# A change to a kernel

A Trainium2 kernel in raw Bass. Each change is traced through the code before it is run; then its result is given, and at the end why.

## The inputs

From the reference program:

~~~python
kernel_name = 'mk_cond_resid_d2_seqx_r4_0ec575'
~~~

The reference program's inputs, by name, type and shape:

~~~text
x: float32 [64, 64, 1024]
itok_B_8_3872: int32 [64]
itok_B_0_7: int32 [64]
L0_cond_log_dt: float32 [64]
L0_cond_C: float32 [64, 64, 2]
L0_cond_log_A_real: float32 [64, 64]
L0_cond_A_imag: float32 [64, 64]
L0_cond_D: float32 [64]
L1_cond_W: float32 [1024, 1024]
L1_cond_Wr: float32 [8, 1024]
L1_cond_A: float32 [8, 16, 1024]
L1_cond_B: float32 [8, 1024, 16]
~~~

## The kernel

This version passes the check below. Parts that the changes do not touch are left out, as marked.

~~~python
import math
from contextlib import ExitStack
from functools import partial
import concourse.bass as bass
from concourse import mybir
F32 = mybir.dt.float32
F32R = mybir.dt.float32r
I32 = mybir.dt.int32
U32 = mybir.dt.uint32
ALU = mybir.AluOpType
ACT = mybir.ActivationFunctionType
P = 128
SEQS, HEADS, LEN = 64, 64, 1024
MODES = 64
CH = LEN // P
# ... lines 16 to 26 left out
POWERS = SPAN + 1
CARRIED = CH - 1
EVENS, ODDS = slice(0, CARRIED, 2), slice(1, CARRIED - 1, 2)
KPITCH = 2 * P
DUO = 4
DUOS = HEADS // DUO
SQUARE, HALF = 32, LEN // 2
MAGIC = 1.5 * 2.0 ** 23
LN2_HI, LN2_LO = 0.693359375, -2.12194440054690583e-4
TWO_PI = 6.283185
def cond_resid_kernel(nc, x, lengths, languages, log_dt, C, log_A_real, A_imag, D, W, Wr, A, B, out):
# ... lines 38 to 40 left out
    with ExitStack() as ctx:
# ... lines 42 to 56 left out
        xt = [sb(f"xt{s}", [P, CH, P]) for s in range(2)]
        u_hi = [sb(f"u_hi{s}", [P, CH, P], F32R) for s in range(2)]
        u_lo = [sb(f"u_lo{s}", [P, CH, P], F32R) for s in range(2)]
# ... lines 60 to 65 left out
        state = sb("state", [P, 2, CARRIED, SEQS])
        swapped = sb("swapped", [P, 2, CARRIED - 1, SEQS])
        s_hi = sb("s_hi", [P, 2, CARRIED, SEQS], F32R)
        s_lo = sb("s_lo", [P, 2, CARRIED, SEQS], F32R)
# ... lines 70 to 77 left out
        warm = sb("warm", [P, 1])
        ratio = sb("ratio", [P, 1])
        half_sum = sb("half_sum", [P, 1])
        weight = sb("weight", [P, 2])
# ... lines 82 to 87 left out
        turn = sb("turn", [P, DUO, POWERS])
        angle = sb("angle", [P, DUO, POWERS])
# ... lines 90 to 100 left out
        toe_rows_back = [bass.AP(t[:, :, :].tensor, P - 1, [[2 * P, P], [P, 2], [-1, P]]) for t in toe]
        pick = sb("pick", [P, 2, 2])
        DT_RE, TURNS, CC_RE, CC_IM, A_RE, AA_RE, A_IM, AA_IM = range(8)
        tab = sb("tab", [P, 8, HEADS])
        gen_tab = sb("gen_tab", [P, 4, DUO])
        second_tab = sb("second_tab", [P, 2])
        scan_tab = sb("scan_tab", [P, 4, DUO])
        pos = sb("pos", [P, POWERS])
        phase = sb("phase", [P, 4])
# ... lines 110 to 124 left out
        dt_re, turns = par[:, 0, 0:MODES], par[:, 1, 0:MODES]
# ... lines 126 to 143 left out
        px = pb("px", [P, CH, P])
        pc = pb("pc", [P, 2, CH, SEQS])
        pmg = pb("pmg", [P, 4, 512])
        pm = pmg[:, 0:3, :]
# ... lines 148 to 158 left out
        W_, A_, WR_, B_ = range(4)
# ... lines 160 to 173 left out
        rows_in = [sem(f"rows_in{s}") for s in range(2)]
        toe_in = [sem(f"toe_in{s}") for s in range(2)]
        result_dma = [sem(f"result_dma{s}") for s in range(2)]
        px_full = sem("px_full")
        xt_ready, uhi_ready, ulo_ready = sem("xt_ready"), sem("uhi_ready"), sem("ulo_ready")
# ... lines 179 to 182 left out
        shi_ready, slo_ready = sem("shi_ready"), sem("slo_ready")
# ... lines 184 to 188 left out
        wt_full, whi_ready, wlo_ready = sem("wt_full"), sem("whi_ready"), sem("wlo_ready")
# ... lines 190 to 193 left out
        par_act, par_dve = sem("par_act"), sem("par_dve")
        prm_full, prm_ready = sem("prm_full"), sem("prm_ready")
        far_step, far_waved, far_magged, chunk_ready = sem("far_step"), sem("far_waved"), sem("far_magged"), sem("chunk_ready")
        gen_staged, scan_staged = sem("gen_staged"), sem("scan_staged")
        turn_ready, mag_ready = sem("turn_ready"), sem("mag_ready")
        angle_step, angle_ready = sem("angle_step"), sem("angle_ready")
        sin_ready, z_ready = sem("sin_ready"), sem("z_ready")
# ... lines 201 to 203 left out
        z_swapped, z2_ready = sem("z_swapped"), sem("z2_ready")
        k_ready, k_stored = sem("k_ready"), sem("k_stored")
        pad_stored = sem("pad_stored")
# ... lines 207 to 213 stand in the diff
        SCAN = 8
        SWAPS = 3
        DT_STEPS = 16
        A_STEPS = 24
        CC_STEPS = 48
        @block.sync
        def _(sp):
# ... lines 221 to 224 left out
            def load_rows(b, m):
                i, s = 2 * b + m, m % 2
                for h in range(2):
                    sp.dma_start(rows[s][h * SEQS:(h + 1) * SEQS, :],
                                 bass.AP(x.tensor, (2 * i + h) * LEN, [[HEADS * LEN, SEQS], [1, LEN]])
                                 ).then_inc(rows_in[s], 16)
            def load_blocks(b, m):
                i, s = 2 * b + m, m % 2
                for k in range(P // SQUARE):
                    for d in range(SEQS // SQUARE):
                        sp.dma_start(
                            rows[s][k * SQUARE:(k + 1) * SQUARE, d * HALF:(d + 1) * HALF].rearrange(
                                "p (n l) -> p n l", l=SQUARE),
                            bass.AP(x.tensor, 2 * i * LEN + k * SQUARE + d * (SQUARE * HEADS * LEN),
                                    [[HEADS * LEN, SQUARE], [P, 2 * CH], [1, SQUARE]])
                        ).then_inc(rows_in[s], 16)
# ... lines 241 to 295 left out
            sp.wait_ge(px_full, 1)
# ... lines 297 to 300 left out
            load_rows(0, 1)
# ... lines 302 to 304 left out
            with nc.allow_non_contiguous_dma(reason="four samples"):
                sp.dma_start(bass.AP(kpad_rows.tensor, P, [[KPITCH, DUO], [1, 1]]), k_first[0:DUO, :]
# ... lines 307 to 314 left out
            sp.wait_ge(px_full, 2)
            load_w(5)
            sp.wait_ge(wt_full, w_tile(0) + 1)
            load_w(4)
# ... lines 319 to 325 stand in the diff
            load_blocks(0, 4)
            sp.wait_ge(pm_free, 6)
# ... lines 328 to 338 left out
            def step(b, m, rows_left=True, first=False):
                if rows_left:
                    sp.wait_ge(xt_ready, 2 * b + m + 3)
                    load_blocks(b, m + 4)
                block_powers(b, m + 3, first)
# ... lines 344 to 350 stand in the diff
                for m in range(2):
                    step(b, m)
# ... lines 353 to 360 left out
                    sp.dma_start(bass.AP(out.tensor, (HEADS - 2 + h) * LEN + c0, [[HEADS * LEN, SEQS], [1, c1 - c0]]),
                                 result[1][h * SEQS:(h + 1) * SEQS, c0:c1]).then_inc(result_dma[1], 16)
# ... lines 363 to 368 stand in the diff
            vec.memset(ident[:, :], 0.0).then_inc(consts, 1)
            pool.wait_ge(consts, 1)
            vec.affine_select(out=ident[:, :], in_=ident[:, :], compare_op=ALU.not_equal, fill=1.0,
                              base=0, pattern=[[-1, P]], channel_multiplier=1).then_inc(ident_ready, 1)
            vec.iota(pos[:, :], [[-1, POWERS]], base=SPAN, channel_multiplier=0,
                     allow_small_or_imprecise_dtypes=True).then_inc(consts, 1)
            vec.iota(sample_no[:, :], [[P, CH]], base=0, channel_multiplier=1,
# ... lines 376 to 381 stand in the diff
            vec.tensor_copy(lang_f[:, :], lang_i[:, :]).then_inc(masks, 1)
            pool.wait_ge(masks, 2)
            for c in range(CH):
                ins = vec.tensor_scalar(valid[:, c, :], len_f[:, :], sample_no[:, c:c + 1], 0.0, ALU.subtract, ALU.max)
# ... lines 386 to 408 stand in the diff
                vec.tensor_copy(gen_tab[:, :, :], tab[:, DT_RE:CC_IM + 1, bass.ds(g * DUO, DUO)]
                                ).then_inc(gen_staged, 1)
            def stage_scan(g):
                vec.tensor_copy(scan_tab[:, :, :], tab[:, A_RE:AA_IM + 1, bass.ds(g * DUO, DUO)]
                                ).then_inc(scan_staged, 1)
            def stage_second(g):
                vec.tensor_copy(second_tab[:, :], tab[:, CC_IM, bass.ds(g * DUO + 2, 2)]).then_inc(second_staged, 1)
# ... lines 416 to 421 stand in the diff
                pool.wait_ge(scan, SCAN * (2 * b + 2))
                stage_scan(b + 1)
                pool.wait_ge(z2_turned, 2 * b + 1)
# ... lines 425 to 439 stand in the diff
                act.wait_ge(wt_full, k + 1)
                turned, hi = tile_views(k, w_hi, bt_hi)
                nc.scalar.activation(hi, turned, ACT.Copy).then_inc(whi_ready, 1)
            def copy_parameters(k, n):
                act.wait_ge(prm_full, n)
                nc.scalar.activation(tab[:, k:k + 2, :], par_psum(k).rearrange("p (k h) -> p k h", k=2), ACT.Copy
                                     ).then_inc(prm_ready, 1)
            def turns_of(g, staged, heads=range(DUO)):
                for h in heads:
                    ins = nc.scalar.activation(turn[:, h, :], pos[:, :], ACT.Identity, bias=phase[:, 0:1],
                                               scale=gen_scalar(TURNS, g, h, staged))
                if heads[-1] == DUO - 1:
                    ins.then_inc(turn_ready, 1)
            def magnitudes(g, staged, reused=False):
                if reused:
                    act.wait_ge(z_ready, g)
                for h in range(DUO):
                    ins = nc.scalar.activation(mag[:, h, :], pos[:, :], ACT.Exp,
                                               scale=gen_scalar(DT_RE, g, h, staged))
                ins.then_inc(mag_ready, 1)
            def waves(g):
                act.wait_ge(angle_ready, g + 1)
                nc.scalar.activation(angle[:, :, :], angle[:, :, :], ACT.Sin, scale=-TWO_PI).then_inc(sin_ready, 1)
            def swap_powers(g, heads=slice(0, DUO)):
                act.wait_ge(z_ready, g + 1)
                for out_half, in_half in (halves, halves[::-1]):
                    ins = nc.scalar.activation(z_swap[out_half, heads, :], Z[in_half, heads, 0:SPAN], ACT.Copy)
                return ins
# ... lines 468 to 479 left out
            def kernel_row(j):
                act.wait_ge(row_full, j + 1)
                nc.scalar.activation(k_row[j][:, :], row_psum[:, j, :], ACT.Copy).then_inc(k_ready, 1)
            def split_rows(b, m, first=False):
                i, s = 2 * b + m, m % 2
                act.wait_ge(px_full, i + 1)
                if not first:
                    act.wait_ge(ylo_ready, i - 1)
                nc.scalar.activation(xt[s][:, :, :], px[:, :, :], ACT.Copy).then_inc(xt_ready, 1)
                if not first:
                    act.wait_ge(conv_done, i - 1)
                nc.scalar.activation(u_hi[s][:, :, :], px[:, :, :], ACT.Copy).then_inc(uhi_ready, 1)
            def split_turned(b, m):
                i, s = 2 * b + m, m % 2
                act.wait_ge(xt_ready, i + 1)
                act.wait_ge(conv_done, i - 1)
                nc.scalar.activation(u_hi[s][:, :, :], xt[s][:, :, :], ACT.Copy).then_inc(uhi_ready, 1)
            def split_toe(b, m, back=toe_back, first=False):
                i, s = 2 * b + m, m % 2
                act.wait_ge(toe_in[s], 16 * (b + m // 2) + 16)
                if not first:
                    act.wait_ge(near_done, i)
                nc.scalar.activation(t_hi[:, :, :], back[s], ACT.Copy).then_inc(thi_ready, 1)
            def split_obs(b, m, first=False):
                i, s = 2 * b + m, m % 2
                act.wait_ge(z_ready, b + m // 2 + 1)
                if not first:
                    act.wait_ge(conv_done, i - 1)
                nc.scalar.activation(zo_hi[s][:, :, :], z_back[s], ACT.Copy, scale=sigma[:, 0:1]
                                     ).then_inc(zhi_ready, 1)
            def split_ctr(b, m):
                act.wait_ge(ct_full, 2 * b + m + 1)
                nc.scalar.activation(c_hi[:, :, :], ct_psum, ACT.Copy).then_inc(chi_ready, 1)
            def split_ct(b, m):
                act.wait_ge(ct_ready, 2 * b + (m - FIRST_BLOCKED + 1))
                nc.scalar.activation(c_hi[:, :, :], ct[:, :, :], ACT.Copy).then_inc(chi_ready, 1)
# ... lines 516 to 519 left out
            def copy_states(b, m, first=False):
                i = 2 * b + m
                act.wait_ge(v_full, i + 1)
                if not first:
                    act.wait_ge(slo_ready, i)
                nc.scalar.activation(state[:, :, EVENS, :], v_psum[:, :, EVENS, :], ACT.Copy).then_inc(evens_ready, 1)
                act.wait_ge(evens_ready, i + 1)
                swap_state(i, slice(0, CARRIED - 1, 2), state).then_inc(v_copied, 1)
            def swap_odd(b, m, n):
                i = 2 * b + m
                act.wait_ge(scan, SCAN * i + 2 * n + 2)
                swap_state(i, slice(2 * n + 1, 2 * n + 2), state).then_inc(swap_ready, 1)
            def split_states(b, m, first=False):
                i = 2 * b + m
                act.wait_ge(scan, SCAN * (i + 1))
                if not first:
                    act.wait_ge(conv_done, i)
                nc.scalar.activation(s_hi[:, :, :, :], state[:, :, :, :], ACT.Copy).then_inc(shi_ready, 1)
            def split_y(b, m):
                s = m % 2
                act.wait_ge(merged, 2 * b + m + 1)
                nc.scalar.activation(y_hi[s][:, :, :], xt[s][:, :, :], ACT.Copy).then_inc(yhi_ready, 1)
            def ratios(b, m):
                act.wait_ge(router, ROUTER * (2 * b + m) + 2)
                nc.scalar.activation(ratio[:, :], top[:, 0:1], ACT.Exp, scale=-1.0, bias=top[:, 1:2]
                                     ).then_inc(ratio_ready, 1)
            def split_gated(b, m):
                act.wait_ge(gt_full, 2 * b + m + 1)
                nc.scalar.activation(gt_hi[:, :], pg[:, 0:P], ACT.Copy).then_inc(gthi_ready, 1)
            def evacuate(b, m, j):
# ... lines 550 to 555 left out
                nc.scalar.activation(result[s][:, c0:c1], pm[:, n, 0:c1 - c0], ACT.Copy).then_inc(pm_free, 1)
# ... lines 557 to 561 left out
                                  result[s][h * SEQS:(h + 1) * SEQS, c0:c1]).then_inc(result_dma[s], 16)
            act.sem_inc(pm_free, 3)
            act.sem_inc(z2_turned, 1)
# ... lines 565 to 591 stand in the diff
            for q in range(2):
                nc.scalar.activation(far_wave[:, q, :, :], far_wave[:, q, :, :], ACT.Sin, scale=-TWO_PI,
                                     bias=phase[:, 2 + q:3 + q]).then_inc(far_waved, 1)
# ... lines 595 to 617 stand in the diff
            weight(6)
            swap_odd(0, 1, 0)
            waves(1)
            weight(7)
            swap_odd(0, 1, 1)
            magnitudes(1, False, reused=True)
            swap_odd(0, 1, 2)
            weight(8)
            split_states(0, 1)
            weight(9)
            swap_powers(1)
            ratios(0, 0)
# ... lines 630 to 636 stand in the diff
            split_obs(0, 2)
            evacuate(0, 0, 0)
            evacuate(0, 0, 1)
            magnitudes(2, False, reused=True)
            split_obs(0, 3)
# ... lines 642 to 662 stand in the diff
                split_toe(b, m + 1)
                evacuate(b, m - 1, 2)
                if rows_left:
                    if m == 1:
                        split_obs(b, m + 2)
                    split_ct(b, m + 2)
                split_states(b, m + 1)
                if rows_left and m == 0:
                    split_obs(b, m + 2)
                if kernels and m == 1:
                    nc.scalar.activation(warm[:, :], phase[:, 0:1], ACT.Exp)
                ratios(b, m)
                if kernels and m == 0:
                    act.wait_ge(gen_staged, b)
                    turns_of(None, True)
                    magnitudes(None, True)
                if kernels and m == 1:
                    swap_powers(b + 2)
                    turn_powers(b + 2, True)
                if rows_left:
                    split_turned(b, m + 2)
# ... lines 684 to 710 left out
        def _(dve):
            n_par = [0]
            def par_step(ins, behind=0):
                n_par[0] += 1
                ins.then_inc(par_dve, 1)
                dve.wait_ge(par_dve, n_par[0] - behind)
# ... lines 717 to 719 left out
            vec.memset(phase[0:MODES, 0:1], 0.25)
            vec.memset(phase[MODES:P, 0:1], 0.0)
            vec.memset(phase[0:MODES, 1:2], 0.0)
            vec.memset(sigma[0:MODES, :], 1.0)
            vec.memset(sigma[MODES:P, :], -1.0)
            vec.memset(phase[MODES:P, 1:2], 0.25).then_inc(tables, 1)
            dve.wait_ge(tables, 1)
# ... lines 727 to 733 stand in the diff
                vec.scalar_tensor_tensor(out=angle[:, :, :], in0=angle[:, :, :], scalar=MAGIC, in1=turn[:, :, :],
                                         op0=ALU.subtract, op1=ALU.subtract).then_inc(angle_ready, 1)
            def powers(g, first=False):
                dve.wait_ge(sin_ready, g + 1)
                dve.wait_ge(mag_ready, g + 1)
                if not first:
                    dve.wait_ge(zlo_ready, 2 * g)
                    dve.wait_ge(z_swapped, g)
                vec.tensor_tensor(Z[:, :, :], angle[:, :, :], mag[:, :, :], ALU.mult).then_inc(z_ready, 1)
            def exact_exp(out, x, n, behind):
                k, q, two_k = ex_k[:, 0:n], ex_q[:, 0:n], ex_2k[:, 0:n]
                yield par_step(vec.tensor_scalar(k, x, 1.0 / math.log(2.0), MAGIC, ALU.mult, ALU.add), behind)
                yield par_step(vec.tensor_scalar(k, k, MAGIC, -126.0, ALU.subtract, ALU.max), behind)
                yield par_step(vec.tensor_scalar(k, k, 127.0, None, ALU.min), behind)
                yield par_step(vec.scalar_tensor_tensor(out=out, in0=k, scalar=-LN2_HI, in1=x,
                                                        op0=ALU.mult, op1=ALU.add), behind)
                yield par_step(vec.scalar_tensor_tensor(out=out, in0=k, scalar=-LN2_LO, in1=out,
                                                        op0=ALU.mult, op1=ALU.add), behind)
# ... lines 752 to 784 left out
            dve.wait_ge(prm_ready, 1)
# ... lines 786 to 789 left out
            ins.then_inc(turn_ready, 1)
            angles(0, more=0)
            dve.wait_ge(par_act, 4)
# ... lines 793 to 809 left out
            powers(0, first=True)
            def far_turns():
                for f in range(2):
                    vec.tensor_scalar(far_turn[:, f, :], tab[:, TURNS, :], float(SPAN << f), None, ALU.mult
                                      ).then_inc(far_step, 1)
            def far_phases():
                dve.wait_ge(far_step, 2)
                for q in range(2):
                    vec.tensor_scalar(far_wave[:, q, :, :], far_turn[:, :, :], phase[:, q:q + 1], MAGIC, ALU.add, ALU.add
                                      ).then_inc(far_step, 1)
                dve.wait_ge(far_step, 4)
                vec.scalar_tensor_tensor(
                    out=far_wave[:, :, :, :].rearrange("p q f h -> p q (f h)"),
                    in0=far_wave[:, :, :, :].rearrange("p q f h -> p q (f h)"), scalar=MAGIC,
                    in1=far_turn[:, :, :].rearrange("p f h -> p (f h)").unsqueeze(1).to_broadcast([P, 2, 2 * HEADS]),
                    op0=ALU.subtract, op1=ALU.subtract).then_inc(far_step, 1)
            def low_weight(k):
                dve.wait_ge(whi_ready, k + 1)
# ... lines 828 to 844 stand in the diff
                    blocks = rows[s][:, d * HALF:(d + 1) * HALF].rearrange("p (h c l) -> p h c l", h=2, l=SQUARE)
                    ins = vec.transpose(turned, blocks)
                ins.then_inc(xt_ready, 1)
            def split_toe(b, m, back=toe_back):
                dve.wait_ge(thi_ready, 2 * b + m + 1)
                vec.tensor_tensor(t_lo[:, :, :], back[m % 2], t_hi[:, :, :].bitcast(F32), ALU.subtract
                                  ).then_inc(tlo_ready, 1)
            def split_obs(b, m):
                s = m % 2
                dve.wait_ge(zhi_ready, 2 * b + m + 1)
                vec.scalar_tensor_tensor(out=zo_lo[s][:, :, :], in0=z_back[s], scalar=sigma[:, 0:1],
                                         in1=zo_hi[s][:, :, :].bitcast(F32), op0=ALU.mult, op1=ALU.subtract
                                         ).then_inc(zlo_ready, 1)
            def split_ctr(b, m, kernel=True):
                i, s = 2 * b + m, m % 2
                dve.wait_ge(chi_ready, i + 1)
                if kernel:
                    vec.reduce_sum(k_col[s][:, :], ct_psum[:, :, 0:MODES], axis=mybir.AxisListType.X).then_inc(k_ready, 1)
                vec.tensor_tensor(c_lo[:, :, :], ct_psum, c_hi[:, :, :].bitcast(F32), ALU.subtract
                                  ).then_inc(clo_ready, 1)
# ... lines 865 to 889 left out
            def turn_first_powers():
                dve.wait_ge(prm_ready, 2)
                dve.wait_ge(z_ready, 1)
# ... lines 893 to 895 left out
            def rotate_first_powers(j):
                if j:
                    dve.wait_ge(z_swapped, 1)
                else:
                    dve.wait_ge(z_half, 2)
                for h in (2 * j, 2 * j + 1):
                    ins = vec.scalar_tensor_tensor(out=Z2[:, h, :], in0=z_swap[:, h, :],
                                                   scalar=gen_scalar(CC_IM, 0, h, False), in1=Z2[:, h, :],
                                                   op0=ALU.mult, op1=ALU.add)
                ins.then_inc((z2_half, z2_ready)[j], 1)
            def scan_states(b, m, staged=True):
                i = 2 * b + m
                start = SCAN * i
                def add(chunks, source, at, name, into=None):
# ... lines 910 to 935 left out
            def split_states(b, m):
                i = 2 * b + m
                dve.wait_ge(shi_ready, i + 1)
                vec.tensor_tensor(s_lo[:, :, :, :], state[:, :, :, :], s_hi[:, :, :, :].bitcast(F32), ALU.subtract
                                  ).then_inc(slo_ready, 1)
            def hold():
                vec.tensor_copy(held[:, :], lang_f[:, :])
            def merge(b, m, behind_conv=hold):
                i, s = 2 * b + m, m % 2
                dve.wait_ge(ulo_ready, i + 1)
                dve.wait_ge(conv_done, i + 1)
                behind_conv()
                for h in range(2):
                    ins = vec.copy_predicated(xt[s][:, :, h * SEQS:(h + 1) * SEQS], valid[:, :, :], pc[:, h, :, :])
                ins.then_inc(merged, 1)
            def split_y(b, m):
                i, s = 2 * b + m, m % 2
                dve.wait_ge(yhi_ready, i + 1)
                vec.tensor_tensor(y_lo[s][:, :, :], xt[s][:, :, :], y_hi[s][:, :, :].bitcast(F32), ALU.subtract
                                  ).then_inc(ylo_ready, 1)
            def route(b, m, behind_logits=hold, behind_top=hold):
# ... lines 957 to 960 left out
                vec.tensor_tensor(logits[:, :], gate[:, L0:L0 + EXPERTS], bias[:, :], ALU.add).then_inc(router, 1)
# ... lines 962 to 973 left out
                vec.reciprocal(weight[:, 0:1], half_sum[:, :]).then_inc(router, 1)
                dve.wait_ge(router, base + 6)
                vec.tensor_tensor(weight[:, 1:2], weight[:, 0:1], ratio[:, :], ALU.mult).then_inc(router, 1)
                vec.tensor_scalar(gate1[:, :], expert_no[:, :], top_no[:, 0:1], weight[:, 0:1],
                                  ALU.is_equal, ALU.mult)
                dve.wait_ge(router, base + 7)
                vec.tensor_scalar(gate2[:, :], expert_no[:, :], top_no[:, 1:2], weight[:, 1:2],
                                  ALU.is_equal, ALU.mult).then_inc(router, 1)
                dve.wait_ge(router, base + 8)
                vec.tensor_tensor(gates[:, :], gate1[:, :], gate2[:, :], ALU.add).then_inc(router, 1)
# ... lines 984 to 987 left out
            def split_gated(b, m):
                dve.wait_ge(gthi_ready, 2 * b + m + 1)
                vec.tensor_tensor(gt_lo[:, :], pg[:, 0:P], gt_hi[:, :].bitcast(F32), ALU.subtract
                                  ).then_inc(gtlo_ready, 1)
# ... lines 992 to 998 stand in the diff
            dve.wait_ge(tables, 2)
            vec.scalar_tensor_tensor(out=k_first[:, :], in0=k_first[:, :], scalar=1.0, in1=d_col[:, :],
                                     op0=ALU.add, op1=ALU.add).then_inc(tables, 1)
# ... lines 1002 to 1004 left out
            for half, q, row in ((halves[0], 0, A_RE), (halves[1], 1, A_RE), (halves[1], 0, A_IM)):
                vec.tensor_tensor(tab[half, row:row + 2, :], far_wave[half, q, :, :], far_mag[half, :, :], ALU.mult)
            vec.scalar_tensor_tensor(out=tab[halves[0], A_IM:A_IM + 2, :], in0=far_wave[halves[0], 1, :, :], scalar=-1.0,
                                     in1=far_mag[halves[0], :, :], op0=ALU.mult, op1=ALU.mult).then_inc(chunk_ready, 1)
            dve.wait_ge(chunk_ready, 1)
            scanning = scan_states(0, 0, staged=False)
            next(scanning)
# ... lines 1012 to 1024 stand in the diff
            merge(0, 0)
            split_y(0, 0)
            low_weight(4)
            low_weight(5)
            scanning = scan_states(0, 1, staged=False)
            next(scanning)
            split_toe(0, 1, toe_rows_back)
            split_obs(0, 1)
            low_weight(6)
            next(scanning)
            low_weight(7)
            next(scanning)
            powers(1)
            next(scanning)
            low_weight(8)
            low_weight(9)
            route(0, 0)
            low_weight(10)
# ... lines 1043 to 1053 stand in the diff
            split_obs(0, 3)
            split_ctr(0, 3)
            next(scanning)
# ... lines 1057 to 1073 stand in the diff
                if rows_left:
                    obs_split = partial(split_obs, b, m + 2)
                    early, late = (obs_split, toe_split) if m else (toe_split, obs_split)
# ... lines 1077 to 1079 left out
                    if kernels and m == 1:
                        powers(b + 2)
                    route(b, m, partial(kernel_column, m + 2), late)
                    turn_rows(b, m + 2)
                else:
                    route(b, m, behind_top=toe_split)
                split_states(b, m + 1)
                if rows_left:
                    split_rows(b, m + 2)
                if kernels and m == 0:
                    angles(b + 2)
                merge(b, m + 1, partial(split_gated, b, m))
# ... lines 1092 to 1096 left out
                if rows_left:
                    dve.wait_ge(scan_staged, b + m // 2 + 1)
                    scanning = scan_states(b, m + 2)
# ... lines 1100 to 1113 left out
        def _(pe):
            pe.wait_ge(ident_ready, 1)
            def turn_weight(k):
                what, place, n = TILE[k]
                loaded, staged = {W_: (w_in[n], w_rows[n]), A_: (a_in, a_rows), WR_: (wr_in, wr_rows),
# ... lines 1119 to 1121 left out
                if before:
                    pe.wait_ge(wlo_ready, before[-1] + 1)
# ... lines 1124 to 1144 left out
            def keep_busy(place, n):
                for _ in range(n):
                    nc.tensor.transpose(place, ident[:, :], ident[:, :])
            def kernel_row(j):
                if j:
                    pe.wait_ge(k_ready, j)
                for h in range(2):
                    ins = nc.tensor.matmul(row_psum[:, j, :], pick[:, h, :], Z2[:, 2 * j + h, :], start=h == 0,
                                           stop=h == 1, skip_group_check=True)
                ins.then_inc(row_full, 1)
# ... lines 1155 to 1159 left out
            def turn_rows(b, m, first=False):
                i, s = 2 * b + m, m % 2
                pe.wait_ge(rows_in[s], 32 * (b + m // 2 + 1))
                if not first:
                    pe.wait_ge(v_copied, i)
                    pe.wait_ge(scan, SCAN * (i - 1) + 1)
                for c in range(CH):
                    ins = nc.tensor.transpose(px[:, c, :], rows[s][:, c * P:(c + 1) * P], ident[:, :])
                ins.then_inc(px_full, 1)
# ... lines 1169 to 1174 left out
            def convolve(b, m, first=False):
                i, s = 2 * b + m, m % 2
                pe.wait_ge(uhi_ready, i + 1)
                pe.wait_ge(ulo_ready, i + 1)
# ... lines 1179 to 1189 left out
                pe.wait_ge(shi_ready, i + 1)
                pe.wait_ge(slo_ready, i + 1)
# ... lines 1192 to 1195 left out
            def control(b, m, alone=False):
# ... lines 1197 to 1200 left out
                pe.wait_ge(uhi_ready, i + 1)
                pe.wait_ge(ulo_ready, i + 1)
# ... lines 1203 to 1221 left out
            def project(b, m, j, c0=0, c1=CH):
# ... lines 1223 to 1234 left out
            def turn_gates(b, m, tables_split=None):
                pe.wait_ge(gated_ready, 2 * b + m + 1)
                if tables_split is not None:
# ... lines 1238 to 1248 left out
            pe.wait_ge(par_dve, A_STEPS)
            turn_parameters(0)
            turn_rows(0, 0, first=True)
            turn_weight(0)
            turn_weight(1)
            pe.wait_ge(par_dve, CC_STEPS)
            pe.wait_ge(prm_ready, 1)
            turn_parameters(CC_RE)
            keep_busy(pm[:, 2, 0:P], 10)
            pe.wait_ge(z2_half, 1)
            pe.wait_ge(prm_ready, 2)
            turn_powers(0, 0, first=True)
            pe.wait_ge(tables, 2)
            kernel_row(0)
            pe.wait_ge(xt_ready, 1)
            control(0, 0)
# ... lines 1265 to 1276 stand in the diff
            control(0, 1)
            wait_y(0, 0)
            pe.wait_ge(wlo_ready, 4)
            project(0, 0, 0, 0, 3)
            turn_weight(6)
            project(0, 0, 0, 3, 6)
            turn_weight(7)
            project(0, 0, 0, 6, 8)
# ... lines 1285 to 1287 left out
            pe.wait_ge(wlo_ready, w_tile(2) + 1)
            project(0, 0, 1, 0, 4)
            turn_weight(9)
            project(0, 0, 1, 4, 8)
            turn_weight(10)
            pe.wait_ge(wlo_ready, 10)
            convolve(0, 1)
            turn_gates(0, 0, 2)
            pe.wait_ge(wlo_ready, WTILES)
            turn_rows(0, 2)
            project(0, 0, 2, 0, 4)
# ... lines 1299 to 1301 left out
            project(0, 0, 2, 4, 7)
            add_loras(0, 0)
            project(0, 0, 2, 7, 8)
            add_lora(BANK_ORDER[2])
            control(0, 2)
# ... lines 1307 to 1320 stand in the diff
                project(b, m, 0)
                project(b, m, 1)
                turn_gates(b, m)
                convolve(b, m + 1)
                if rows_left:
                    control(b, m + 2, alone=True)
                project(b, m, 2, 0, 3)
                add_loras(b, m)
                project(b, m, 2, 3, 8)
# ... lines 1330 to 1337 left out
            project(LOOPS + 1, 1, 0)
            project(LOOPS + 1, 1, 1)
# ... lines 1340 to 1346 left out
def kernel(**inputs):
# ... lines 1348 to 1361 left out
~~~

## The check

Each version is built for the chip and then run in the instruction-level simulator with its race detector on. The run must end, and the outputs must be finite and agree with the reference within bounds. A version can fail by a data race, a semaphore race, a deadlock, NaN or inf, wrong values, a read of memory that it has not written, or a refusal by the build. The simulator fills memory that was never written with NaN and refuses most reads of bytes that still belong to an earlier tile. The race detector takes semaphore waits and drains, with what follows from them, as order. Queue order serves between TensorE's matmuls and transposes, except in the row-tile case below; on another engine it does not order a compute instruction's write after an earlier compute instruction's read, whatever the distance. It also counts as data races, when nothing orders them, two engines on one PSUM bank and 32-partition quadrant, reads included; two matmuls from different row tiles of one tiling mode into one bank and quadrant; and two Pool instructions in which different Q7 cores both read or both write the same 16 partitions, the cores being counted from each operand's start partition. A wait on an engine's compute instruction covers its earlier compute instructions. Most reads of SBUF or PSUM bytes last written under another tensor's name are refused, padding included.

## Change 1, to the kernel above

~~~diff
--- before.py
+++ after.py
@@ -207,7 +207,7 @@
         block = ctx.enter_context(nc.Block())
         LOOPS = PAIRS // 2 - 2
         START = 16
-        TURNED_BY_PE = 64
+        FIRST_LOADS = (64, 32 + 16 * 8)
         BLOCK_LOADS = 16 * 8
         FIRST_BLOCKED = 4
         ROUTER = 9
@@ -319,7 +319,7 @@
             sp.wait_ge(wt_full, w_tile(1) + 1)
             load_rows(0, 2)
             sp.wait_ge(wt_full, w_tile(5) + 1)
-            load_rows(0, 3)
+            load_blocks(0, 3)
             store_kernel(0, 2)
             load_toe(0, 2)
             sp.wait_ge(px_full, 3)
@@ -344,7 +344,7 @@
                 store_result(b, m)
                 store_kernel(b, m + 3)
                 load_toe(b, m + 3)
-            sp.wait_ge(px_full, 4)
+            sp.wait_ge(xt_ready, 4)
             load_blocks(0, 5)
             step(0, 1, rows_left=False, first=True)
             with sp.Fori(1, LOOPS) as b:
@@ -363,6 +363,15 @@
             store_last(0, range(2))
             store_last(1, range(2))
             store_last(2, range(1))
+        def scan_scalar(k, j, h, staged):
+            if staged:
+                n = 2 * (j % 2) + h
+                return scan_tab[:, k - A_RE, n:n + 1]
+            return tab[:, k, 2 * j + h:2 * j + h + 1]
+        def gen_scalar(k, g, h, staged):
+            if staged:
+                return gen_tab[:, k, h:h + 1]
+            return tab[:, k, DUO * g + h:DUO * g + h + 1]
         @block.gpsimd
         def _(pool):
             vec = nc.gpsimd
@@ -376,6 +385,10 @@
                      allow_small_or_imprecise_dtypes=True).then_inc(consts, 1)
             vec.iota(expert_no[:, :], [[1, EXPERTS]], base=0, channel_multiplier=0,
                      allow_small_or_imprecise_dtypes=True).then_inc(consts, 1)
+            pool.wait_ge(uhi_ready, 1)
+            pool.wait_ge(xt_ready, 1)
+            vec.tensor_tensor(u_lo[0][:, :, :], xt[0][:, :, :], u_hi[0][:, :, :].bitcast(F32), ALU.subtract
+                              ).then_inc(ulo_ready, 1)
             pool.wait_ge(small_in, 48)
             pool.wait_ge(consts, 4)
             vec.tensor_copy(len_f[:, :], len_i[:, :]).then_inc(masks, 1)
@@ -386,23 +399,42 @@
             ins.then_inc(masks, 1)
             vec.tensor_scalar(bias[:, :], expert_no[:, :], lang_f[:, :], LANG_BIAS, ALU.is_equal, ALU.mult
                               ).then_inc(masks, 1)
+            def turns_of(g):
+                pool.wait_ge(prm_ready, 1)
+                pool.wait_ge(angle_ready, g)
+                for h in range(DUO):
+                    ins = vec.tensor_scalar(turn[:, h, :], pos[:, :], gen_scalar(TURNS, g, h, False), phase[:, 0:1],
+                                            ALU.mult, ALU.add)
+                ins.then_inc(turn_ready, 1)
+            def angles(g):
+                pool.wait_ge(turn_ready, g + 1)
+                pool.wait_ge(z_ready, g)
+                vec.tensor_scalar(angle[:, :, :], turn[:, :, :], MAGIC, None, ALU.add).then_inc(angle_step, 1)
+                pool.wait_ge(angle_step, 2 * g)
+                vec.tensor_scalar(angle[:, :, :], angle[:, :, :], MAGIC, None, ALU.subtract).then_inc(angle_step, 1)
+                pool.wait_ge(angle_step, 2 * g + 1)
+                vec.tensor_tensor(angle[:, :, :], angle[:, :, :], turn[:, :, :], ALU.subtract).then_inc(angle_ready, 1)
+            def split_rows(b, m):
+                i, s = 2 * b + m, m % 2
+                pool.wait_ge(xt_ready, i + 1)
+                pool.wait_ge(uhi_ready, i + 1)
+                pool.wait_ge(ulo_ready, i)
+                vec.tensor_tensor(u_lo[s][:, :, :], xt[s][:, :, :], u_hi[s][:, :, :].bitcast(F32), ALU.subtract
+                                  ).then_inc(ulo_ready, 1)
+            def split_states(b, m):
+                pool.wait_ge(shi_ready, 2 * b + m + 1)
+                vec.tensor_tensor(s_lo[:, :, :, :], state[:, :, :, :], s_hi[:, :, :, :].bitcast(F32), ALU.subtract
+                                  ).then_inc(slo_ready, 1)
+            turns_of(1)
             pool.wait_ge(b_in, 32)
             for o in range(8):
                 vec.tensor_copy(b_sorted[:, o, :, :], b_rows[:, :, o, :]).then_inc(b_ready, 1)
-            pool.wait_ge(xt_ready, 2)
-            pool.wait_ge(uhi_ready, 2)
-            pool.wait_ge(ulo_ready, 1)
-            vec.tensor_tensor(u_lo[1][:, :, :], xt[1][:, :, :], u_hi[1][:, :, :].bitcast(F32), ALU.subtract
-                              ).then_inc(ulo_ready, 1)
-            pool.wait_ge(turn_ready, 2)
-            vec.tensor_scalar(angle[:, :, :], turn[:, :, :], MAGIC, None, ALU.add).then_inc(angle_step, 1)
-            pool.wait_ge(angle_step, 2)
-            vec.tensor_scalar(angle[:, :, :], angle[:, :, :], MAGIC, None, ALU.subtract).then_inc(angle_step, 1)
-            pool.wait_ge(angle_step, 3)
-            vec.tensor_tensor(angle[:, :, :], angle[:, :, :], turn[:, :, :], ALU.subtract).then_inc(angle_ready, 1)
-            pool.wait_ge(shi_ready, 2)
-            vec.tensor_tensor(s_lo[:, :, :, :], state[:, :, :, :], s_hi[:, :, :, :].bitcast(F32), ALU.subtract
-                              ).then_inc(slo_ready, 1)
+            angles(1)
+            split_rows(0, 1)
+            turns_of(2)
+            split_states(0, 1)
+            angles(2)
+            split_rows(0, 2)
             pool.wait_ge(prm_ready, 2)
             pool.wait_ge(chunk_ready, 1)
             def stage_gen(g):
@@ -416,6 +448,7 @@
             pool.wait_ge(scan, SCAN * 2)
             stage_scan(1)
             stage_second(2)
+            split_rows(0, 3)
             with pool.Fori(1, LOOPS) as b:
                 pool.wait_ge(z2_turned, 2 * b)
                 stage_gen(b + 2)
@@ -425,15 +458,6 @@
                 stage_second(b + 2)
             pool.wait_ge(scan, SCAN * (2 * LOOPS + 2))
             stage_scan(LOOPS + 1)
-        def scan_scalar(k, j, h, staged):
-            if staged:
-                n = 2 * (j % 2) + h
-                return scan_tab[:, k - A_RE, n:n + 1]
-            return tab[:, k, 2 * j + h:2 * j + h + 1]
-        def gen_scalar(k, g, h, staged):
-            if staged:
-                return gen_tab[:, k, h:h + 1]
-            return tab[:, k, DUO * g + h:DUO * g + h + 1]
         @block.scalar
         def _(act):
             def weight(k):
@@ -565,27 +589,27 @@
             act.sem_inc(z_stored, START)
             for s in range(2):
                 act.sem_inc(result_dma[s], START)
-            act.wait_ge(par_dve, A_STEPS)
+            act.wait_ge(par_dve, DT_STEPS)
             act.wait_ge(tables, 2)
-            nc.scalar.activation(sin1, turns, ACT.Sin, scale=TWO_PI).then_inc(par_act, 1)
-            nc.scalar.activation(sin_half, turns, ACT.Sin, scale=TWO_PI / 2).then_inc(par_act, 1)
-            copy_parameters(0, 1)
             nc.scalar.activation(expo, dt_re, ACT.Exp).then_inc(par_act, 1)
             nc.scalar.activation(tanh_half, dt_re, ACT.Tanh, scale=0.5).then_inc(par_act, 1)
+            copy_parameters(0, 1)
             act.wait_ge(consts, 3)
             act.wait_ge(prm_ready, 1)
             magnitudes(0, False)
             for f in range(2):
                 nc.scalar.activation(far_mag[:, f, :], tab[:, DT_RE, :], ACT.Exp, scale=float(SPAN << f)
                                      ).then_inc(far_magged, 1)
+            act.wait_ge(par_dve, A_STEPS)
+            nc.scalar.activation(sin1, turns, ACT.Sin, scale=TWO_PI).then_inc(par_act, 1)
+            nc.scalar.activation(sin_half, turns, ACT.Sin, scale=TWO_PI / 2).then_inc(par_act, 1)
+            act.wait_ge(px_full, 1)
+            nc.scalar.activation(u_hi[0][:, :, :], px[:, :, :], ACT.Copy).then_inc(uhi_ready, 1)
             waves(0)
+            nc.scalar.activation(xt[0][:, :, :], px[:, :, :], ACT.Copy).then_inc(xt_ready, 1)
             copy_parameters(CC_RE, 2)
             swap_powers(0, slice(0, 2)).then_inc(z_half, 1)
-            act.wait_ge(px_full, 1)
-            nc.scalar.activation(u_hi[0][:, :, :], px[:, :, :], ACT.Copy).then_inc(uhi_ready, 1)
             split_ctr(0, 0)
-            act.wait_ge(ulo_ready, 1)
-            nc.scalar.activation(xt[0][:, :, :], px[:, :, :], ACT.Copy).then_inc(xt_ready, 1)
             kernel_row(0)
             weight(0)
             act.wait_ge(far_step, 5)
@@ -595,23 +619,21 @@
             copy_states(0, 0, first=True)
             weight(1)
             swap_odd(0, 0, 0)
+            split_obs(0, 0, first=True)
+            swap_odd(0, 0, 1)
+            swap_odd(0, 0, 2)
+            split_toe(0, 0, toe_rows_back, first=True)
+            split_states(0, 0, first=True)
             swap_powers(0, slice(2, 4))
-            swap_odd(0, 0, 1)
             turn_second_powers()
-            swap_odd(0, 0, 2)
-            split_obs(0, 0, first=True)
+            weight(2)
+            split_rows(0, 1, first=True)
             split_ctr(0, 1)
             kernel_row(1)
-            split_toe(0, 0, toe_rows_back, first=True)
-            split_states(0, 0, first=True)
-            weight(2)
             weight(3)
-            split_rows(0, 1, first=True)
-            turns_of(1, False, range(0, 2))
+            weight(4)
             split_y(0, 0)
-            weight(4)
             weight(5)
-            turns_of(1, False, range(2, 4))
             copy_states(0, 1)
             split_toe(0, 1, toe_rows_back)
             split_obs(0, 1, first=True)
@@ -630,7 +652,6 @@
             weight(10)
             turn_powers(1, False)
             split_gated(0, 0)
-            turns_of(2, False)
             split_rows(0, 2)
             split_y(0, 1)
             split_ctr(0, 2)
@@ -642,21 +663,22 @@
             evacuate(0, 0, 2)
             copy_states(0, 2)
             split_ctr(0, 3)
-            for n in range(3):
-                swap_odd(0, 2, n)
+            swap_odd(0, 2, 0)
+            waves(2)
+            swap_odd(0, 2, 1)
+            split_turned(0, 3)
+            swap_odd(0, 2, 2)
+            nc.scalar.activation(warm[:, :], phase[:, 0:1], ACT.Exp)
+            ratios(0, 1)
             split_states(0, 2)
-            ratios(0, 1)
-            waves(2)
             split_toe(0, 2)
+            swap_powers(2)
             split_gated(0, 1)
-            split_rows(0, 3)
-            swap_powers(2)
             turn_powers(2, False)
+            split_y(0, 2)
+            copy_states(0, 3)
             evacuate(0, 1, 0)
             evacuate(0, 1, 1)
-            copy_states(0, 3)
-            split_y(0, 2)
-            nc.scalar.activation(warm[:, :], phase[:, 0:1], ACT.Exp)
             for n in range(3):
                 swap_odd(0, 3, n)
             def step(b, m, rows_left=True, kernels=True):
@@ -727,7 +749,7 @@
             for h in range(2):
                 vec.memset(pick[0:MODES, h, h:h + 1], 1.0)
             vec.tensor_scalar(phase[:, 2:4], phase[:, 0:2], TWO_PI, None, ALU.mult).then_inc(tables, 1)
-            def angles(g, more=1):
+            def angles(g, more=2):
                 dve.wait_ge(turn_ready, g + 1)
                 vec.tensor_scalar(angle[:, :, :], turn[:, :, :], MAGIC, None, ALU.add).then_inc(angle_step, 1)
                 dve.wait_ge(angle_step, g + 1 + more)
@@ -828,17 +850,15 @@
                 turned, hi = tile_views(k, w_hi, bt_hi)
                 vec.tensor_tensor(tile_views(k, w_lo, bt_lo)[1], turned, hi.bitcast(F32), ALU.subtract
                                   ).then_inc(wlo_ready, 1)
-            def split_rows(b, m, source=None):
-                i, s = 2 * b + m, m % 2
-                if source is None:
-                    dve.wait_ge(xt_ready, i + 1)
-                    source = xt[s]
+            def split_rows(b, m):
+                i, s = 2 * b + m, m % 2
+                dve.wait_ge(xt_ready, i + 1)
                 dve.wait_ge(uhi_ready, i + 1)
-                vec.tensor_tensor(u_lo[s][:, :, :], source[:, :, :], u_hi[s][:, :, :].bitcast(F32), ALU.subtract
+                vec.tensor_tensor(u_lo[s][:, :, :], xt[s][:, :, :], u_hi[s][:, :, :].bitcast(F32), ALU.subtract
                                   ).then_inc(ulo_ready, 1)
             def turn_rows(b, m):
                 i, s = 2 * b + m, m % 2
-                dve.wait_ge(rows_in[s], TURNED_BY_PE + BLOCK_LOADS * (b + m // 2 - 1))
+                dve.wait_ge(rows_in[s], FIRST_LOADS[s] + BLOCK_LOADS * (b + m // 2 - 1))
                 dve.wait_ge(ylo_ready, i - 1)
                 for d in range(SEQS // SQUARE):
                     turned = xt[s][:, :, :].rearrange("p c (h d b) -> p h c d b", h=2, b=SQUARE)[:, :, :, d, :]
@@ -992,7 +1012,6 @@
             turn_first_powers()
             rotate_first_powers(0)
             far_turns()
-            split_rows(0, 0, source=px)
             split_ctr(0, 0, kernel=False)
             far_phases()
             dve.wait_ge(d_in, 16)
@@ -1012,13 +1031,13 @@
             low_weight(1)
             next(scanning)
             next(scanning)
-            rotate_first_powers(1)
+            split_obs(0, 0)
             next(scanning)
-            split_obs(0, 0)
-            split_ctr(0, 1, kernel=False)
             split_toe(0, 0, toe_rows_back)
             split_states(0, 0)
+            rotate_first_powers(1)
             low_weight(2)
+            split_ctr(0, 1, kernel=False)
             low_weight(3)
             dve.wait_ge(masks, 4)
             dve.wait_ge(xt_ready, 1)
@@ -1043,11 +1062,10 @@
             rotate_powers(1, False)
             split_gated(0, 0)
             merge(0, 1)
-            angles(2)
-            split_rows(0, 2)
             split_y(0, 1)
             split_ctr(0, 2)
             split_obs(0, 2)
+            turn_rows(0, 3)
             dve.wait_ge(scan_staged, 1)
             scanning = scan_states(0, 2)
             next(scanning)
@@ -1057,17 +1075,13 @@
             next(scanning)
             next(scanning)
             route(0, 1)
+            powers(2)
+            split_toe(0, 2)
             split_states(0, 2)
-            split_toe(0, 2)
-            powers(2)
-            split_gated(0, 1)
-            split_rows(0, 3)
-            merge(0, 2)
             rotate_pair(2, 0, [gen_scalar(CC_IM, 2, h, False) for h in range(2)])
-            scanning = scan_states(0, 3)
-            next(scanning)
+            merge(0, 2, partial(split_gated, 0, 1))
             split_y(0, 2)
-            for _ in scanning:
+            for _ in scan_states(0, 3):
                 pass
             def step(b, m, rows_left=True, kernels=True, ahead=True):
                 toe_split = partial(split_toe, b, m + 1)
@@ -1265,12 +1279,12 @@
             turn_weight(2)
             turn_rows(0, 1)
             keep_busy(pg[:, 0:P], 24)
+            pe.wait_ge(wlo_ready, 2)
+            convolve(0, 0, first=True)
             turn_powers(0, 1)
             kernel_row(1)
             pe.wait_ge(k_ready, 2)
             turn_weight(3)
-            pe.wait_ge(wlo_ready, 2)
-            convolve(0, 0, first=True)
             turn_weight(4)
             pe.wait_ge(merged, 1)
             turn_weight(5)
@@ -1307,14 +1321,14 @@
             turn_powers(0, 3)
             wait_y(0, 1)
             project(0, 1, 0)
-            turn_rows(0, 3)
             project(0, 1, 1)
             project(0, 1, 2, 0, 4)
             turn_gates(0, 1, 4)
             convolve(0, 2)
+            control(0, 3, alone=True)
+            project(0, 1, 2, 4, 6)
             add_loras(0, 1)
-            control(0, 3)
-            project(0, 1, 2, 4, 8)
+            project(0, 1, 2, 6, 8)
             add_lora(BANK_ORDER[2])
             def step(b, m, rows_left=True):
                 wait_y(b, m)
~~~

### Trace

1. The diff, hunk by hunk:
   - Constants: `FIRST_LOADS = (64, 160)` replaces `TURNED_BY_PE`.
   - SP: head pair 3 comes in by `load_blocks(0, 3)`, and the load of pair 5 waits on `xt_ready` 4.
   - Scalar helpers move above the Pool block.
   - Pool: takes u_lo for i=0..3, `turns_of(1)`, `turns_of(2)`, `angles(1)`, `angles(2)` and s_lo for i=1.
   - ACT prologue: Exp and Tanh start at `DT_STEPS`. The Sins, u_hi[0] and xt[0] move, and so do swaps, weights, `waves(2)` and `ratios(0, 1)`; `split_turned(0, 3)` replaces `split_rows(0, 3)`.
   - DVE: `more=2`. `split_rows` loses `source`. `turn_rows(0, 3)` is added, and the later prologue is reordered.
   - PE: `convolve(0, 0)` moves up, `turn_rows(0, 3)` goes, and `control(0, 3, alone=True)` follows `convolve(0, 2)`.

2. `rows_in[1]` counts. `load_rows(0, 1)` gives 2*16 = 32. `load_blocks(0, 3)` issues 4*2 = 8 DMAs, which is 128, so the total is 160. DVE waits `FIRST_LOADS[1] + 128*(0+1-1)` = 160. For i=5 it waits 288, and the semaphore then holds 288. On slot 0, `load_rows(0, 2)` completes 64 and i=4 waits 192 = 64+128. The counts agree. `load_blocks(0, 5)` overwrites rows[1] only after `xt_ready` 4, which DVE's transpose raises. `load_blocks(0, 3)` keeps the `wt_full` wait that guarded the old `load_rows(0, 3)`, and writes the same tile.

3. `xt_ready` now has ACT for 1..3 and DVE for 4. Could DVE's increment come before ACT's third? `turn_rows(0, 3)` stands after DVE's `split_y(0, 1)`, which waits `yhi_ready` 2. ACT raises that after `split_rows(0, 2)`, so the third is complete. The xt[1] overwrite also follows Pool's read of i=1, since `merge(0, 1)` waited `ulo_ready` 2, and ACT's read through `yhi_ready` 2.

4. `angle_step` counts. DVE g=0 makes 1. Pool g=1 adds to 2, waits 2, goes to 3, waits 3. Pool g=2 goes to 4 and 5, with waits 4 and 5. DVE g=3 goes to 6 and waits 3+1+2 = 6. Later trips add one each. `turn_ready` runs DVE 1, Pool 2, Pool 3, ACT 4, and `angles(3)` waits 4.

5. turn and angle hazards. `turns_of(1)` waits `angle_ready` 1, so DVE has finished reading turn. `phase` was complete before `tables` 2, which ACT waited before it raised `prm_ready` 1, and Pool waits `prm_ready` 1. `pos` is covered by `pool.wait_ge(consts, 4)`. `angles(g)` waits `z_ready` g, so `powers(g-1)` has read angle. ACT's later turn writes follow `waves(2)`, which waits `angle_ready` 3. The scalars are [P, 1] fp32 SBUF operands and no PSUM is touched, so Pool may run them.

6. Pool u_lo. For i=0 it waits both `uhi_ready` 1 and `xt_ready` 1. For i=2, `uhi_ready` 3 implies `conv_done` 1, so u_lo[0] is free. For i=3, `split_turned(0, 3)` waits `conv_done` 2, so u_lo[1] is free. Merges wait `ulo_ready` before they overwrite xt.

7. Can DVE's fifth `ulo_ready` increment meet a wait meant for Pool's fourth? In step (1, 0), DVE runs `split_rows` before `merge(1, 1)`, which waits 4. But PE's `control(0, 3)` waits `ulo_ready` 4 before it produces v. `copy_states(0, 3)` waits `v_full` 4, and DVE finishes `scan_states(0, 3)` before the step. Pool's fourth is therefore ordered first. `slo_ready` goes DVE, Pool, DVE, and the third follows `shi_ready` 3, hence `conv_done` 2, which needed the second.

8. px reads. ACT now copies xt[0] without waiting on u_lo, but nobody else reads these rows in px: DVE's `source=px` is gone. PE waits `xt_ready` 1 before `control(0, 0)`. For i=1, `uhi_ready` follows the xt copy, and control waits on it.

9. ACT start. `par_act` still reaches 4: Exp, Tanh, Sin, Sin. Before the Sins `copy_parameters(0, 1)` needs `prm_full` 1, which PE gives after `A_STEPS`, and the visible DVE wait for 4 comes after `angles(0, more=0)`. There is no printed cycle. Whether `dt_re` is final at par step 16 lies in left-out lines 752 to 784. The name `DT_STEPS` fits, but it does not prove it.

10. First convolve. PE needs shi, slo, thi/tlo, zhi/zlo and `wlo_ready` 2. ACT reaches `split_states(0, 0)` without anything from `turn_powers(0, 1)`. DVE reaches its own `split_states` before `rotate_first_powers(1)` and `split_ctr(0, 1)`. Then `rotate_first_powers(1)` feeds `turn_powers(0, 1)`, `split_rows(0, 1)` needs only `px_full` 2, and `weight(3)` needs `k_ready` 2, which ACT's `kernel_row(1)` has just raised. `weight(4)` precedes `merged` 1 on PE as well, and `weight(5)` follows `split_y(0, 0)`. This closes without a cycle. PSUM aliases of `ct_psum` and `row_psum` are left out; the kept `k_ready` 2 wait before `turn_weight(3)` stays with the bank reuse that it visibly precedes.

11. Middle of the prologue.
   - Pool's chain before `stage_scan(1)` needs `z_ready` 2 and `uhi_ready` 3. `powers(1)` is ahead of DVE's `scan_staged` wait, and ACT's `split_rows(0, 2)` needs `px_full` 3, `ylo_ready` 1 and `conv_done` 1. None of these needs scan 2.
   - ACT in scan 2: `waves(2)` needs Pool's `angles(2)`, which comes before staging. `split_turned(0, 3)` needs `xt_ready` 4, which DVE raised before the scan. `swap_odd(0, 2, 2)` precedes `ratios(0, 1)`, so the scan can finish before `route(0, 1)`.
   - DVE `powers(2)` needs sin 3, `zlo_ready` 4 from `split_obs(0, 3)`, and `z_swapped` 2; all are earlier. Next come `split_toe(0, 2)` and `split_states(0, 2)`, whose ACT halves precede `swap_powers(2)`.
   - `rotate_pair(2, 0)` depends on ACT's `turn_powers(2)`, behind `split_gated(0, 1)`, hence on PE's `turn_gates(0, 1, 4)`, which precedes `convolve(0, 2)`. So DVE's `merge(0, 2)` coming after the rotation makes no cycle.

12. PE tail. `control(0, 3, alone=True)` no longer has `turn_rows` and its `v_copied` and `scan` waits ahead of it. The loop uses the same `alone` form where no row transposes precede; its body is left out. Its inputs u_hi, u_lo and c are ready by steps 6 and 11. `add_loras(0, 1)` needs the DVE gated split, which runs inside `merge(0, 2)` after `conv_done` 3, already issued. `split_y(0, 2)` then waits `merged` 3, `copy_states(0, 3)` waits `v_full` 4 and `slo_ready` 3, and the evacuations follow. All close.

13. Weighing. No printed line shows a fault. The riskiest new access is DVE's transpose from rows[1] into xt[1], closed by the 160 count, by `merge(0, 1)`'s `ulo_ready` wait, by `split_y(0, 1)`'s `yhi_ready` wait and by `turn_rows`'s own `ylo_ready` 2 wait. The residual doubt is `dt_re` at `DT_STEPS` and the hidden PSUM aliases around the earlier convolve. The forecast is a pass.

Verdict before the run: it passes the check (chance of passing: 80 in 100).

### Result

The version passed the check.

## Why change 1 passed

A near version failed with a data race:

~~~text
RaceCondition: Single-core race (core 0)
READ(angle) without proper synchronization with prior op WRITE(angle) which is DVE instruction #242, but this READ is only synchronized with DVE instructions through #239.
Prior Instruction I-1545 : DVE TensorScalarPtr wait:S[turn_ready]>=R[DVE_tmp_1542] out=[dt.float32@angle_set:[[516, 128], [1, 516]]] in=[dt.float32@turn_set:[[516, 128], [1, 516]], 12582912] op0=AluOpType.add reverse0=False op1=AluOpType.bypass reverse1=False apply_transpose=False is_tensor_scalar_addr=False is_scalar_tensor_tensor=False is_tensor_tensor_scan=False negate_second_output=False  update:S[angle_step]++1
[cut]
~~~

From that version to this one:

~~~diff
--- before.py
+++ after.py
@@ -620,11 +620,11 @@
             weight(1)
             swap_odd(0, 0, 0)
-            swap_powers(0, slice(2, 4))
+            split_obs(0, 0, first=True)
             swap_odd(0, 0, 1)
-            turn_second_powers()
             swap_odd(0, 0, 2)
-            split_obs(0, 0, first=True)
             split_toe(0, 0, toe_rows_back, first=True)
             split_states(0, 0, first=True)
+            swap_powers(0, slice(2, 4))
+            turn_second_powers()
             weight(2)
             split_rows(0, 1, first=True)
@@ -750,5 +750,5 @@
                 vec.memset(pick[0:MODES, h, h:h + 1], 1.0)
             vec.tensor_scalar(phase[:, 2:4], phase[:, 0:2], TWO_PI, None, ALU.mult).then_inc(tables, 1)
-            def angles(g, more=1):
+            def angles(g, more=2):
                 dve.wait_ge(turn_ready, g + 1)
                 vec.tensor_scalar(angle[:, :, :], turn[:, :, :], MAGIC, None, ALU.add).then_inc(angle_step, 1)
@@ -1269,5 +1269,5 @@
             pe.wait_ge(prm_ready, 1)
             turn_parameters(CC_RE)
-            keep_busy(pm[:, 2, 0:P], 14)
+            keep_busy(pm[:, 2, 0:P], 10)
             pe.wait_ge(z2_half, 1)
             pe.wait_ge(prm_ready, 2)
~~~

The easiest place to break is the count on `angle_step`. DVE makes 1 for group 0. Pool's `angles(1)` adds two, giving 3, and the new `angles(2)` adds two more, giving 5. DVE's next call, `angles(3)`, raises it to 6 with its first write of `angle`, then reads `angle` in `scalar_tensor_tensor`. With `def angles(g, more=2)` the wait is 3+1+2 = 6, so it needs that very write. Each later group adds one to both sides.

The near version kept `more=1`: the wait was 5, already met by Pool, so it ordered nothing. Its message fits: a READ of `angle` against the prior DVE `TensorScalarPtr` that updates `S[angle_step]++1`, instruction #242, with sync only through #239. The `turn_ready` wait held in a register places it in the loop; the reader is not named, and is likely the `scalar_tensor_tensor` that follows.

In the kernel before the change `more=1` was right: Pool made only one group, so the count stood at 3 and DVE's `angles(2)` waited for 4.

The rule comes from the message and from the Trainium skill's page "VectorE: DVE Perf Modes": the pipeline drain does not make a same-engine read after write safe, and a semaphore does. On a chip the near version could read stale elements (not run).

The trace in hindsight. The forecast was right. Step 4 decided it: it recounts 1, 3, 5, then 6 with the wait `3+1+2 = 6`, the exact point where the near version raced. It was not ranked in step 13, which named the transpose into `xt[1]` as riskiest; that access also holds, by 160 = 32+128 and the `ulo_ready`, `yhi_ready` and `ylo_ready` 2 waits.



Steps 9, 10 and 12 rested partly on left-out lines: when `dt_re` is final, the PSUM aliases around the earlier convolve, and the body of `control`. The pass settles these for the simulator's check only.

To carry over. When another engine takes over one more group of a shared counting semaphore, recount the total at the first remaining user and check that its wait still requires its own latest increment, not one already met.
